# A change to a kernel

A Trainium2 kernel in raw Bass. Each change is traced through the code before it is run; then its result is given, and at the end why.

## The inputs

From the reference program:

~~~python
kernel_name = 'mk_macaron_d1_jaxref_r8_7f8258'
~~~

The reference program's inputs, by name, type and shape:

~~~text
L0_attn_x: float32 [8, 512, 128]
L0_attn_Wq: float32 [128, 1024]
L0_attn_Wk: float32 [128, 1024]
L0_attn_Wv: float32 [128, 1024]
L0_attn_Wo: float32 [1024, 128]
L0_ffn_gate_weight: float32 [32, 128]
L0_ffn_gate_bias: float32 [32]
L0_ffn_w_gate: float32 [32, 128, 64]
L0_ffn_w_up: float32 [32, 128, 64]
L0_ffn_w_down: float32 [32, 64, 128]
L0_ffn_shared_w_gate: float32 [128, 64]
L0_ffn_shared_w_up: float32 [128, 64]
L0_ffn_shared_w_down: float32 [64, 128]
L0_ffn_anchor_w_gate: float32 [16, 128, 32]
L0_ffn_anchor_w_up: float32 [16, 128, 32]
L0_ffn_anchor_w_down: float32 [16, 32, 128]
~~~

## The kernel

This version passes the check below. Parts that the changes do not touch are left out, as marked.

~~~python
from contextlib import ExitStack
import numpy as np
import concourse.bass as bass
from concourse import mybir
ALU = mybir.AluOpType
ACT = mybir.ActivationFunctionType
AX = mybir.AxisListType
F32 = mybir.dt.float32
F32R = mybir.dt.float32r
BF16 = mybir.dt.bfloat16
U32 = mybir.dt.uint32
P = 128
TB = 4
CH = TB * P
E, G, TOPK, MI = 32, 4, 6, 64
EG = E // G
L, AI = 16, 32
ROWS = 64
HT = (E * MI + L * AI + MI + P - 1) // P
H, DK = 16, 64
# ... lines 21 to 27 left out
GT = HT // CONV_GROUPS
def constants():
    ident = np.eye(P, dtype=np.float32)
    sel = np.zeros((P, HT, P), np.float32)
    for row in range(HT * P):
        if row < E * MI:
            src = row // MI
        elif row < E * MI + L * AI:
# ... lines 36 to 38 left out
        sel[src, row // P, row % P] = 1.0
        sel[ROWS + src, row // P, row % P] = 1.0
# ... lines 41 to 43 left out
    small = np.concatenate([ident, mask, iota.reshape(P, -1), tie.reshape(P, -1)], 1)
    return small.astype(np.float32), sel.reshape(P, -1)
def build(nc, x_in, wg_in, wu_in, wd_in, gate_in, bias_in, wqT_in, wkT_in, wvT_in, wo_in,
# ... lines 47 to 49 left out
    NC = T // CH
    HC = HT * P
    ctx = ExitStack()
    with ctx:
        def sb(name, shape, dt=F32):
            return ctx.enter_context(nc.sbuf_tensor(name, shape, dt))
# ... lines 56 to 58 left out
        ident = small[:, 0:P]
# ... lines 60 to 62 left out
        ident_bf, mask_bf = half[:, 0:P], half[:, P:2 * P]
        sel = sb("sel", [P, HC], F32R)
        gate_w = sb("gate_w", [P, E])
        bias = sb("bias", [P, E])
        wg = [sb(f"wg_{n}", [P, HC], F32R) for n in ("hi", "lo")]
        wu = [sb(f"wu_{n}", [P, HC], F32R) for n in ("hi", "lo")]
        wd = [sb(f"wd_{n}", [P, HC], F32R) for n in ("hi", "lo")]
# ... lines 70 to 72 left out
        mh = [sb(f"m_{n}", [P, H * P], F32R) for n in ("hi", "lo")]
# ... lines 74 to 76 left out
        mean_var = sb("mean_var", [P, TB, 2])
        mean = sb("mean", [P, NT])
        var_eps = sb("var_eps", [P, NT])
# ... lines 80 to 90 stand in the diff
        t2 = [sb(f"t2_{i}", [P, TB * G, 2]) for i in range(4)]
        t1 = [sb(f"t1_{i}", [P, TB * G, 1]) for i in range(4)]
        gscore = sb("gscore", [P, TB * G, 1])
# ... lines 94 to 104 left out
        wsum_e = sb("wsum_e", [P, TB, 1])
        wrec = sb("wrec", [P, TB, 1])
        wfac = sb("wfac", [P, TB, 1])
# ... lines 108 to 120 stand in the diff
        ffn_f = prob[:, :, :].rearrange("p a b -> p (a b)")
        silu = [ffn_f[:, i * CH:(i + 1) * CH] for i in (0, 1)]
        z = [ffn_f[:, i * CH:(i + 1) * CH] for i in (2, 3, 4)]
        NZ = 5
        pT_flat = [t[:, :, :].rearrange("p a b -> p (a b)") for t in pT]
# ... lines 126 to 132 stand in the diff
            gate_up_ps spread_ps silu_done gated_done z_done z_hi z_lo down_ps
            y_evac yT_ps x_added
            mb_ps mb_hi mb_lo zeroed
            a_xn a_xT_ps a_xT_sb a_xT_hi a_xT_lo a_xres a_xn_hi a_xn_lo
            yh_ps yh_hi yh_lo s_ps max_done exp_done rec_done norm_done
            pT_ps pT_hi pT_lo ctx_ps ctx_sb out_ps out_added stored""".split()
# ... lines 139 to 142 left out
        def f32(ap):
            return ap.bitcast(F32)
        def mm3(pe, o, w, m, start, stop):
# ... lines 146 to 151 stand in the diff
            return g * HT + (j - 1 if j > 1 else -j)
        def part_slot(j):
            return j % 4 if j < HT - 1 else 4
        def part_slot_free(g, j):
            return tiles(g, j) - (HT if j == HT - 1 else 4 if j > 3 else 5)
        ROUTE = 40
        def weight_heads(k):
            k %= H // TB
            return [(k // 2) * 2 * TB + 2 * i + k % 2 for i in range(TB)]
# ... lines 161 to 166 stand in the diff
                cols = slice(k * GT * P, (k + 1) * GT * P)
                for w, src in enumerate((wg_in, wu_in, wd_in)):
                    sp.dma_start(stage[:, k % 2, w, :], src[:, cols]).then_inc(w_loads[k], 16)
            sp.dma_start(small[:, :], small_in).then_inc(s["consts_loaded"], 16)
            sp.dma_start(gate_w[:, :], gate_in).then_inc(s["consts_loaded"], 16)
            sp.dma_start(bias[:, :], bias_in.partition_broadcast(P)).then_inc(s["consts_loaded"], 16)
            for c in range(NC):
                sp.dma_start(x[:, c * TB:(c + 1) * TB, :],
                             x_in[c * CH:(c + 1) * CH, :].rearrange("(t p) d -> p t d", p=P)) \
# ... lines 176 to 185 left out
            with sp.Fori(0, NC) as c:
                sp.wait_ge(s["x_added"], (c + NC) + 1)
                sp.dma_start(out[bass.ds(c * CH, CH), :].rearrange("(t p) d -> p t d", p=P),
                             x[:, bass.ds(c * TB, TB), :]).then_inc(s["stored"], 16)
            sp.wait_ge(s["stored"], 16 * NC)
        @block.tensor
        def _(pe):
            def to_columns(dst, src, n=TB):
                for t in range(n):
                    m = pe.transpose(dst[:, t * P:(t + 1) * P], src[:, t, :], ident)
                return m
            def prep_xT(g):
# ... lines 198 to 204 stand in the diff
                m.then_inc(s["logits_ps"], 1)
            def prep_cwT(g):
                pe.wait_ge(s["route"], (g + 1) * ROUTE)
# ... lines 208 to 231 stand in the diff
                c = slice(j * P, (j + 1) * P)
                mm3(pe, psY[:, :], [w[:, c] for w in wd], [zp[0][part_slot(j)], zp[1][part_slot(j)]],
                    j == 0, j == HT - 1).then_inc(s["down_ps"], 1)
            def post_yT(g):
                pe.wait_ge(s["y_evac"], g + 1)
                to_columns(psM, yT.rearrange("p (t d) -> p t d", t=TB)).then_inc(s["yT_ps"], 1)
            def ffn_chunk(g, first, last, setup=False):
                for j in range(HT):
# ... lines 240 to 242 left out
                    if j == 2 and not last:
                        prep_xT(g + 1)
                    if j == 4 and not last:
                        prep_logits(g + 1)
                    if j == 7 and not first:
                        if not last:
                            pe.wait_ge(s["sigmoid_done"], g + 2)
                        post_yT(g - 1)
                    if j == HT - 1 and not last:
# ... lines 252 to 255 left out
                        prep_cwT(g + 1)
# ... lines 257 to 260 left out
                    elif not first:
                        down(g - 1, HT - LAG + j, False)
            def ffn(g0):
                prep_xT(g0)
                prep_logits(g0)
                pe.wait_ge(s["sigmoid_done"], g0 + 1)
                prep_cwT(g0)
                if g0 == 0:
                    pe.wait_ge(s["sel_loaded"], 16)
                ffn_chunk(g0, True, False, setup=g0 == 0)
                with pe.Fori(g0 + 1, g0 + NC - 1) as g:
                    ffn_chunk(g, False, False)
                ffn_chunk(g0 + NC - 1, False, True)
                for j in range(HT - LAG, HT):
                    down(g0 + NC - 1, j, False)
                pe.wait_ge(s["x_added"], g0 + NC - 1)
                post_yT(g0 + NC - 1)
            def a_prep(b):
                pe.wait_ge(s["a_xn"], b + 1)
                to_columns(psYh, xn).then_inc(s["a_xT_ps"], 1)
# ... lines 281 to 311 stand in the diff
                for i, (kb, q) in enumerate(blocks):
                    o = q * (q + 1) // 2 * P + kb * P
                    m = pe.transpose(psPT[part][:, i * P:(i + 1) * P], prob[:, h % 2, o:o + P], ident)
                m.then_inc(s["pT_ps"], 1)
# ... lines 316 to 331 stand in the diff
                m = mm3(pe, psC[:, q0:CH], [t[:, kb, :] for t in xnp],
                        [t[:, h % 2, o:o + w] for t in pT], kb == 0, kb == 3)
                if kb == 3:
                    m.then_inc(s["ctx_ps"], 1)
            def head_out(b, h, first):
# ... lines 337 to 340 left out
                for t in range(TB):
                    m = pe.matmul(psO[:, t * P:(t + 1) * P], ctxT[:, h % 2, t * P:(t + 1) * P],
                                  bh[:, h * P:(h + 1) * P], start=(h == 0 and t == 0),
                                  stop=(h == H - 1 and t == TB - 1), skip_group_check=True)
                m.then_inc(s["out_ps"], 1)
            def attn_slot(b, sl, first, last):
                nxt = lambda k: (b, sl + k) if sl + k < H else (b + 1, sl + k - H)
                prv = lambda k: (b, sl - k) if sl >= k else (b - 1, sl - k + H)
                have_y = not (last and sl + 2 >= H)
                have_s = not (last and sl + 1 >= H)
# ... lines 351 to 384 stand in the diff
                    if k == 0:
                        pe.wait_ge(s["gated_done"], NC * HT)
                    if k > 1:
                        pe.wait_ge(s["mb_hi"], k - 1)
                        pe.wait_ge(s["mb_lo"], min(k - 1, H // TB))
                    for i in range(TB):
                        h = weight_heads(k)[i]
                        r = slice((h % 2) * DK, (h % 2) * DK + DK)
                        a, c = (0, 1) if k < H // TB else (2, 3)
                        m = pe.matmul(psG[k % 2][:, i * P:(i + 1) * P], attn_w[r, a, h // 2, :],
                                      attn_w[r, c, h // 2, :], start=True, stop=True,
                                      skip_group_check=True)
                    m.then_inc(s["mb_ps"], 1)
                pe.wait_ge(s["x_added"], NC)
                a_prep(0)
                pe.wait_ge(s["zeroed"], 1)
                pe.wait_ge(s["cw_const"], 1)
# ... lines 402 to 409 stand in the diff
                with pe.Fori(1, NC - 1) as b:
                    for sl in range(H):
                        attn_slot(b, sl, False, False)
                for sl in range(H):
                    attn_slot(NC - 1, sl, False, True)
                for kb in range(TB):
                    head_pv(NC - 1, H - 1, kb, False)
# ... lines 417 to 423 left out
        def _(act):
            def row_std(n):
                act.wait_ge(s["stat_bn"], n * NC)
# ... lines 427 to 449 stand in the diff
                    act.wait_ge(s["down_ps"], part_slot_free(g, j))
                nc.scalar.activation(zp[0][part_slot(j)], z[j % 3], ACT.Copy).then_inc(s["z_hi"], 1)
            def y_copy(g):
                act.wait_ge(s["down_ps"], tiles(g, HT - 1))
                nc.scalar.activation(yT, psY[:, :], ACT.Copy).then_inc(s["y_evac"], 1)
            def split_group_hi(k):
                act.wait_ge(w_loads[k], 48)
                c = slice(k * GT * P, (k + 1) * GT * P)
                for w, dst in enumerate((wg, wu, wd)):
                    nc.scalar.activation(dst[0][:, c], stage[:, k % 2, w, :], ACT.Copy) \
                        .then_inc(s["wsplit_hi"], 1)
            def ffn_chunk(g, first, last, setup=False):
                for j in range(HT):
                    if j == 3 and not last:
# ... lines 464 to 466 left out
                    if j == 5 and not last:
                        prep_sigmoid(g + 1)
                    act.wait_ge(s["gate_up_ps"], tiles(g, j))
                    if not (first and j < 2):
                        act.wait_ge(s["gated_done"], two_ago(g, j))
                    nc.scalar.activation(silu[j % 2], psG[j % 2][:, :], ACT.Silu) \
                        .then_inc(s["silu_done"], 1)
                    if j > 0:
                        z_hi(g, j - 1, first and (j - 1 < 4 or j == HT))
# ... lines 476 to 516 stand in the diff
                n = b * H + h
                act.wait_ge(s["pT_ps"], n * 3 + part + 1)
                if not early:
                    act.wait_ge(s["ctx_ps"], n - 1)
                o, w = ((0, 512), (640, 512), (1152, 256))[part]
                nc.scalar.activation(pT[0][:, h % 2, o:o + w], psPT[part][:, 0:w], ACT.Copy) \
                    .then_inc(s["pT_hi"], 1)
            def ctx_copy(b, h, early):
# ... lines 525 to 528 left out
                nc.scalar.activation(ctxT[:, h % 2, :], psC[:, :], ACT.Copy).then_inc(s["ctx_sb"], 1)
            def attn_slot(b, sl, first, last):
                nxt = lambda k: (b, sl + k) if sl + k < H else (b + 1, sl + k - H)
                prv = lambda k: (b, sl - k) if sl >= k else (b - 1, sl - k + H)
                have_y = not (last and sl + 2 >= H)
                have_s = not (last and sl + 1 >= H)
# ... lines 535 to 544 stand in the diff
                pT_hi(b, sl, 1, first and sl < 2)
# ... lines 546 to 558 stand in the diff
                    src = psG[k % 2][:, :].rearrange("p (j d) -> p j d", d=P)
                    if k < H // TB:
                        nc.scalar.activation(head_columns(mh[0], k), src, ACT.Copy,
                                             scale=float(DK) ** -0.5).then_inc(s["mb_hi"], 1)
                    else:
# ... lines 564 to 571 stand in the diff
                y_hi(0, 1, True)
                for sl in range(H):
                    attn_slot(0, sl, True, False)
                with act.Fori(1, NC - 1) as b:
# ... lines 576 to 589 left out
        def _(dve):
            def finish_std(n):
                k = (n - 1) * 5
                dve.wait_ge(s["stat_act"], n)
                nc.vector.reciprocal(rstd0[:, :], std[:, :]).then_inc(s["stat_dve"], 1)
                dve.wait_ge(s["stat_dve"], k + 1)
                nc.vector.tensor_tensor(newton[:, :], rstd0[:, :], rstd0[:, :], ALU.mult) \
                    .then_inc(s["stat_dve"], 1)
                dve.wait_ge(s["stat_dve"], k + 2)
                nc.vector.tensor_tensor(newton[:, :], newton[:, :], var_eps[:, :], ALU.mult) \
                    .then_inc(s["stat_dve"], 1)
                dve.wait_ge(s["stat_dve"], k + 3)
                nc.vector.tensor_scalar(newton[:, :], newton[:, :], -0.5, 1.5, ALU.mult, ALU.add) \
                    .then_inc(s["stat_dve"], 1)
                dve.wait_ge(s["stat_dve"], k + 4)
                nc.vector.tensor_tensor(rstd[:, :], rstd0[:, :], newton[:, :], ALU.mult) \
                    .then_inc(s["stat_dve"], 1)
                dve.wait_ge(s["stat_dve"], k + 5)
            def chunk_stats(c, k):
                nc.vector.tensor_copy(pace[:, :], ident[:, 0:1])
                for t in range(TB):
                    m = nc.vector.bn_stats(bn[:, t, :], x[:, bass.ds(c * TB + t, 1), :]
# ... lines 612 to 614 left out
                nc.vector.tensor_copy(pace[:, :], ident[:, 0:1])
# ... lines 616 to 619 left out
                nc.vector.tensor_copy(mean[:, bass.ds(c * TB, TB)], mean_var[:, :, 0])
                nc.vector.tensor_scalar(var_eps[:, bass.ds(c * TB, TB)], mean_var[:, :, 1],
                                        EPS, None, ALU.add).then_inc(s["stat_bn"], 1)
            def normalise(c, done):
                for t in range(TB):
                    m = nc.vector.tensor_scalar(
                        xn[:, t, :], x[:, bass.ds(c * TB + t, 1), :].rearrange("p a d -> p (a d)"),
                        mean[:, bass.ds(c * TB + t, 1)], rstd[:, bass.ds(c * TB + t, 1)],
                        ALU.subtract, ALU.mult)
                m.then_inc(s[done], 1)
            def split_group_lo(k):
                c = slice(k * GT * P, (k + 1) * GT * P)
                for w, dst in enumerate((wg, wu, wd)):
                    dve.wait_ge(s["wsplit_hi"], k * 3 + w + 1)
                    nc.vector.tensor_tensor(dst[1][:, c], stage[:, k % 2, w, :], f32(dst[0][:, c]),
                                            ALU.subtract).then_inc(s["wsplit_lo"], 1)
            def step(ins):
                ins.then_inc(s["route"], 1)
            tt = nc.vector.tensor_tensor
            def route_scores(g):
                dve.wait_ge(s["sigmoid_done"], g + 1)
                step(tt(sc[:, :, :], score[:, :, :], bias[:, :].unsqueeze(1).broadcast_to([P, TB, E]),
                        ALU.add))
                dve.wait_ge(s["route"], g * ROUTE + 1)
                v = sc[:, :, :].rearrange("p t (a b) -> p (t a) b", a=G)
                step(tt(t4[0][:, :, :], v[:, :, 0:4], v[:, :, 4:8], ALU.max))
                step(tt(t4[1][:, :, :], v[:, :, 0:4], v[:, :, 4:8], ALU.min))
            def route_top2(g):
                hi, lo = t4
                dve.wait_ge(s["route"], g * ROUTE + 3)
                step(tt(t2[0][:, :, :], hi[:, :, 0:2], hi[:, :, 2:4], ALU.max))
                step(tt(t2[1][:, :, :], hi[:, :, 0:2], hi[:, :, 2:4], ALU.min))
                step(tt(t2[2][:, :, :], lo[:, :, 0:2], lo[:, :, 2:4], ALU.max))
                dve.wait_ge(s["route"], g * ROUTE + 6)
                step(tt(t2[3][:, :, :], t2[1][:, :, :], t2[2][:, :, :], ALU.max))
            def route_group_score(g):
                hi, lo = t2[0], t2[3]
                dve.wait_ge(s["route"], g * ROUTE + 7)
                step(tt(t1[0][:, :, :], hi[:, :, 0:1], hi[:, :, 1:2], ALU.max))
                step(tt(t1[1][:, :, :], hi[:, :, 0:1], hi[:, :, 1:2], ALU.min))
                step(tt(t1[2][:, :, :], lo[:, :, 0:1], lo[:, :, 1:2], ALU.max))
                dve.wait_ge(s["route"], g * ROUTE + 10)
                step(tt(t1[3][:, :, :], t1[1][:, :, :], t1[2][:, :, :], ALU.max))
                dve.wait_ge(s["route"], g * ROUTE + 11)
                step(tt(gscore[:, :, :], t1[0][:, :, :], t1[3][:, :, :], ALU.add))
            def route_group_rank(g):
# ... lines 666 to 669 left out
                step(tt(gcmp[0][:, :, :, :], other, own, ALU.is_gt))
                step(tt(gcmp[1][:, :, :, :], other, own, ALU.is_equal))
                dve.wait_ge(s["route"], g * ROUTE + 14)
                step(tt(gcmp[2][:, :, :, :], gcmp[1][:, :, :, :], tie, ALU.mult))
                dve.wait_ge(s["route"], g * ROUTE + 15)
                step(tt(gcmp[1][:, :, :, :], gcmp[0][:, :, :, :], gcmp[2][:, :, :, :], ALU.add))
            def route_mask(g):
                dve.wait_ge(s["route"], g * ROUTE + 16)
                step(nc.vector.tensor_reduce(grank[:, :, 0], gcmp[1][:, :, :, :]
                                             .rearrange("p t a b -> p (t a) b"), AX.X, ALU.add))
                dve.wait_ge(s["route"], g * ROUTE + 17)
                step(nc.vector.tensor_scalar(gpen[:, :, :], grank[:, :, :], 1.5, NEG,
                                             ALU.is_gt, ALU.mult))
                dve.wait_ge(s["route"], g * ROUTE + 18)
                step(tt(masked[:, :, :].rearrange("p t (a b) -> p (t a) b", a=G),
                        sc[:, :, :].rearrange("p t (a b) -> p (t a) b", a=G),
                        gpen[:, :, :].broadcast_to([P, TB * G, EG]), ALU.add))
            def route_topk(g):
                dve.wait_ge(s["route"], g * ROUTE + 19)
                nc.vector.tensor_copy(pace[:, :], ident[:, 0:1])
                for t in range(TB):
                    step(nc.vector.max(top[:, t, :], masked[:, t, :]))
            def route_places(g):
                dve.wait_ge(s["route"], g * ROUTE + 23)
                nc.vector.tensor_copy(pace[:, :], ident[:, 0:1])
# ... lines 695 to 698 left out
            def route_onehot(g):
                dve.wait_ge(s["route"], g * ROUTE + 28)
                step(tt(onehot[:, :, :, :], iota.unsqueeze(1).broadcast_to([P, TB, E, TOPK]),
                        topf[:, :, 0:TOPK].unsqueeze(2).broadcast_to([P, TB, E, TOPK]),
                        ALU.is_equal))
            def route_chosen(g):
                dve.wait_ge(s["route"], g * ROUTE + 29)
                step(nc.vector.tensor_reduce(chosen[:, :, :], onehot[:, :, :, :], AX.X, ALU.add))
                step(tt(anch[:, :, :], onehot[:, :, 0:E:2, 0], onehot[:, :, 1:E:2, 0], ALU.add))
            def route_weights(g):
                dve.wait_ge(s["route"], g * ROUTE + 31)
                step(tt(wts[:, :, :], chosen[:, :, :], score[:, :, :], ALU.mult))
                step(nc.vector.tensor_scalar(cw[:, :, E:E + L], anch[:, :, :], 0.05, None, ALU.mult))
                dve.wait_ge(s["route"], g * ROUTE + 33)
                step(nc.vector.tensor_reduce(wsum[:, :, 0], wts[:, :, :], AX.X, ALU.add))
                dve.wait_ge(s["route"], g * ROUTE + 34)
                step(nc.vector.tensor_scalar(wsum_e[:, :, :], wsum[:, :, :], 1e-20, None, ALU.add))
            def route_scale(g):
                dve.wait_ge(s["route"], g * ROUTE + 35)
                step(nc.vector.reciprocal(wrec[:, :, :], wsum_e[:, :, :]))
                dve.wait_ge(s["route"], g * ROUTE + 36)
                step(nc.vector.tensor_scalar(wfac[:, :, :], wrec[:, :, :], 0.1, None, ALU.mult))
                dve.wait_ge(s["route"], g * ROUTE + 37)
                step(tt(cw[:, :, 0:E], wts[:, :, :], wfac[:, :, :].broadcast_to([P, TB, E]), ALU.mult))
            def route_parts(g, first):
# ... lines 724 to 726 left out
                step(nc.vector.tensor_copy(cw2[:, :, 0:ROWS].bitcast(F32R), cw[:, :, :]))
                dve.wait_ge(s["route"], g * ROUTE + 39)
                step(tt(cw2[:, :, ROWS:], cw[:, :, :], cw2[:, :, 0:ROWS], ALU.subtract))
# ... lines 730 to 740 stand in the diff
                dve.wait_ge(s["yT_ps"], g + 1)
                tt(xs, xs, psM[:, :].rearrange("p (t d) -> p t d", t=TB), ALU.add) \
                    .then_inc(s["x_added"], 1)
# ... lines 744 to 746 left out
            def ffn_chunk(g, g0, first, last, before):
                for j in range(HT):
                    if j == 0 and not last:
                        dve.wait_ge(s["xT_ps"], g + 1)
                        normalise(g + 1 - g0, "xn_ready")
                    dve.wait_ge(s["silu_done"], tiles(g, j))
                    if not (first and j < 3):
                        dve.wait_ge(s["z_lo"], tiles(g, j) - 3)
# ... lines 755 to 760 stand in the diff
                        route_parts(g + 1, False)
# ... lines 762 to 775 stand in the diff
                ffn_chunk(g0 + NC - 1, g0, False, True, before)
                add_y(g0 + NC - 1, before)
            def a_rows(b, first):
                if not first:
                    dve.wait_ge(s["a_xT_ps"], b)
                    dve.wait_ge(s["a_xn_lo"], b)
                normalise(b, "a_xn")
# ... lines 783 to 794 stand in the diff
                    dve.wait_ge(s["ctx_ps"], b * H)
                nc.vector.tensor_copy(xnp[0][:, :, :], xn[:, :, :]).then_inc(s["a_xn_hi"], 1)
                dve.wait_ge(s["a_xn_hi"], b + 1)
                tt(xnp[1][:, :, :], xn[:, :, :], f32(xnp[0][:, :, :]), ALU.subtract) \
                    .then_inc(s["a_xn_lo"], 1)
            def y_lo(b, h):
                n = b * H + h
                dve.wait_ge(s["yh_hi"], n + 1)
                tt(yh[1][:, h % 2, :], psYh[:, :], f32(yh[0][:, h % 2, :]), ALU.subtract) \
# ... lines 804 to 811 stand in the diff
                dve.wait_ge(s["pT_hi"], n * 3 + part + 1)
# ... lines 813 to 828 stand in the diff
                xs = x[:, bass.ds(b * TB, TB), :]
                tt(xs, xs, psO[:, :].rearrange("p (t d) -> p t d", t=TB), ALU.add) \
                    .then_inc(s["out_added"], 1)
                dve.wait_ge(s["out_added"], b + 1)
                chunk_stats(b, b + 2 * NC)
            def attn_slot(b, sl, first, last):
                nxt = lambda k: (b, sl + k) if sl + k < H else (b + 1, sl + k - H)
                have_y = not (last and sl + 2 >= H)
# ... lines 837 to 864 stand in the diff
                    nc.vector.scalar_tensor_tensor(
                        out=head_columns(mh[1], k),
                        in0=psG[k % 2][:, :].rearrange("p (j d) -> p j d", d=P),
                        scalar=float(DK) ** -0.5, in1=f32(head_columns(mh[0], k)),
                        op0=ALU.mult, op1=ALU.subtract).then_inc(s["mb_lo"], 1)
                dve.wait_ge(s["down_ps"], NC * HT)
                for t in pT:
                    m = nc.vector.memset(t[:, :, 512:640].bitcast(F32), 0.0)
# ... lines 873 to 884 stand in the diff
                with dve.Fori(1, NC - 1) as b:
                    for sl in range(H):
                        attn_slot(b, sl, False, False)
# ... lines 888 to 890 left out
            dve.wait_ge(s["consts_loaded"], 48)
# ... lines 892 to 903 left out
            finish_std(3)
            ffn(NC, None)
# ... lines 906 to 919 stand in the diff
           L0_ffn_anchor_w_down):
    import concourse.bacc as bacc
    from concourse.bass_utils import run_bass_kernel_spmd
    x = np.asarray(L0_attn_x)
    B, S, D = x.shape
    def hidden_columns(experts, anchors, shared):
        parts = [np.asarray(w).transpose(1, 0, 2).reshape(D, -1) for w in (experts, anchors)]
        parts.append(np.asarray(shared))
        w = np.zeros((D, HT * P), np.float32)
        w[:, :sum(p.shape[1] for p in parts)] = np.concatenate(parts, 1)
        return w
    down = np.zeros((HT * P, D), np.float32)
# ... lines 932 to 935 left out
    small, sel = constants()
    arrays = {
# ... lines 938 to 940 left out
        "w_down": down.reshape(HT, P, D).transpose(1, 0, 2).reshape(P, HT * D),
# ... lines 942 to 947 left out
        "small": small, "sel": sel,
# ... lines 949 to 957 left out
~~~

## The check

Each version is built for the chip and then run in the instruction-level simulator with its race detector on. The run must end, and the outputs must be finite and agree with the reference within bounds. A version can fail by a data race, a semaphore race, a deadlock, NaN or inf, wrong values, a read of memory that it has not written, or a refusal by the build. The simulator fills memory that was never written with NaN and refuses most reads of bytes that still belong to an earlier tile. The race detector takes semaphore waits and drains, with what follows from them, as order. Queue order serves between TensorE's matmuls and transposes, except in the row-tile case below; on another engine it does not order a compute instruction's write after an earlier compute instruction's read, whatever the distance. It also counts as data races, when nothing orders them, two engines on one PSUM bank and 32-partition quadrant, reads included; two matmuls from different row tiles of one tiling mode into one bank and quadrant; and two Pool instructions in which different Q7 cores both read or both write the same 16 partitions, the cores being counted from each operand's start partition. A wait on an engine's compute instruction covers its earlier compute instructions. Most reads of SBUF or PSUM bytes last written under another tensor's name are refused, padding included.

## Change 1, to the kernel above

~~~diff
--- before.py
+++ after.py
@@ -80,11 +80,11 @@
         std = sb("std", [P, NT])
         rstd0 = sb("rstd0", [P, NT])
         newton = sb("newton", [P, NT])
+        pool_pace = sb("pool_pace", [P, 2 * TB])
         pace = sb("pace", [P, 1])
         rstd = sb("rstd", [P, NT])
         xn = sb("xn", [P, TB, P])
-        xT = sb("xT", [P, CH])
-        xTp = [sb(f"xT_{n}", [P, CH], F32R) for n in ("hi", "lo")]
+        xT_parts = [sb(f"xT_{n}", [P, 2 * CH], F32R) for n in ("hi", "lo")]
         score = sb("score", [P, TB, E])
         sc = sb("sc", [P, TB, E])
         t4 = [sb(f"t4_{i}", [P, TB * G, 4]) for i in range(2)]
@@ -108,13 +108,14 @@
         anch = sb("anch", [P, TB, L])
         cw = sb("cw", [P, TB, ROWS])
         cw2 = sb("cw2", [P, TB, 2 * ROWS])
-        cwT = sb("cwT", [P, CH], F32R)
         prob = sb("prob", [P, 2, PW])
         pT = [sb(f"pT_{n}", [P, 2, PT_W], F32R) for n in ("hi", "lo")]
         yh = [sb(f"y_{n}", [P, 2, CH], F32R) for n in ("hi", "lo")]
-        xnp = [sb(f"xn_{n}", [P, TB, P], F32R) for n in ("hi", "lo")]
+        row_parts = sb("row_parts", [P, 2, TB, P], F32R)
+        xnp = [row_parts[:, i, :, :] for i in (0, 1)]
         ctxT = sb("ctxT", [P, 2, CH])
-        yT = ctxT[:, 0, :]
+        yT, xT = ctxT[:, 0, :], ctxT[:, 1, :]
+        cwT_ring = row_parts[:, :, :, :].rearrange("p a b c -> p (a b c)")
         nmax = sb("nmax", [P, 2, TB])
         rsum = sb("rsum", [P, 2, TB])
         rrec = sb("rrec", [P, 2, TB])
@@ -126,7 +127,7 @@
         zp = [[t[:, i * CH:(i + 1) * CH] for i in range(NZ)] for t in pT_flat]
         bank = [ctx.enter_context(nc.psum_tensor(f"bank{i}", [P, 512], F32)) for i in range(8)]
         psG, psU, psW, psY, psM = bank[0:2], bank[2:4], bank[4:6], bank[6], bank[7]
-        psS, psPT, psYh, psC, psO = bank[0:2], bank[2:5], bank[5], bank[6], bank[7]
+        psS, psPT, psYh, psC, psO = bank[0:3], [bank[3], bank[4], bank[3]], bank[5], bank[6], bank[7]
         names = """consts_loaded sel_loaded attn_w_loaded
             wsplit_hi wsplit_lo stat_dve stat_act stat_rows stat_bn cw_const
             xn_ready xT_ps xT_sb logits_ps sigmoid_done route cwT_ps cwT_sb xT_hi xT_lo
@@ -146,6 +147,10 @@
             pe.matmul(o, w[0], m[0], start=start, stop=False, skip_group_check=True)
             pe.matmul(o, w[0], m[1], start=False, stop=False, skip_group_check=True)
             return pe.matmul(o, w[1], m[0], start=False, stop=stop, skip_group_check=True)
+        def of_chunk(ring, c, o=0, w=CH):
+            if isinstance(c, int):
+                return ring[:, (c % 2) * CH + o:(c % 2) * CH + o + w]
+            return ring[:, bass.ds((c % 2) * CH + o, w)]
         def tiles(g, j):
             return g * HT + j + 1
         def two_ago(g, j):
@@ -161,6 +166,9 @@
         def head_columns(t, k):
             h = weight_heads(k)[0]
             return t[:, :].rearrange("p (j two d) -> p j two d", two=2, d=P)[:, h // 2:h // 2 + TB, h % 2, :]
+        def scores_of(qb):
+            o = 2 * P if qb == 0 else 0
+            return psS[(2, 2, 1, 0)[qb]][:, o:o + (qb + 1) * P]
         @block.sync
         def _(sp):
             def load_group(sp, k):
@@ -198,7 +206,7 @@
                 pe.wait_ge(s["xn_ready"], g + 1)
                 to_columns(psM, xn).then_inc(s["xT_ps"], 1)
             def prep_logits(g):
-                pe.wait_ge(s["xT_sb"], g + 1)
+                pe.wait_ge(s["xT_hi"], g + 1)
                 for t in range(TB):
                     m = pe.matmul(psM[:, t * E:(t + 1) * E], xT[:, t * P:(t + 1) * P], gate_w[:, :],
                                   start=True, stop=True, skip_group_check=True)
@@ -208,24 +216,22 @@
                 to_columns(psM, cw2).then_inc(s["cwT_ps"], 1)
             def gate_up(g, j, first):
                 if j == 0:
-                    pe.wait_ge(s["xT_hi"], g + 1)
                     pe.wait_ge(s["xT_lo"], g + 1)
                 if not (first and j < 2):
-                    pe.wait_ge(s["silu_done"], two_ago(g, j))
                     pe.wait_ge(s["gated_done"], two_ago(g, j))
                 c = slice(j * P, (j + 1) * P)
-                mm3(pe, psG[j % 2][:, :], [w[:, c] for w in wg], [t[:, :] for t in xTp], True, True)
-                mm3(pe, psU[j % 2][:, :], [w[:, c] for w in wu], [t[:, :] for t in xTp], True, True) \
+                xp = [of_chunk(t, g) for t in xT_parts]
+                mm3(pe, psG[j % 2][:, :], [w[:, c] for w in wg], xp, True, True)
+                mm3(pe, psU[j % 2][:, :], [w[:, c] for w in wu], xp, True, True) \
                     .then_inc(s["gate_up_ps"], 1)
             def spread(g, j, first):
                 if j == 0:
                     pe.wait_ge(s["cwT_sb"], g + 1)
                 if not (first and j < 2):
                     pe.wait_ge(s["z_done"], two_ago(g, j))
-                pe.matmul(psW[j % 2][:, :], sel[:, j * P:(j + 1) * P], cwT[:, :],
+                pe.matmul(psW[j % 2][:, :], sel[:, j * P:(j + 1) * P], of_chunk(cwT_ring, g),
                           start=True, stop=True).then_inc(s["spread_ps"], 1)
             def down(g, j, first):
-                pe.wait_ge(s["z_hi"], tiles(g, j))
                 pe.wait_ge(s["z_lo"], tiles(g, j))
                 if j == 0 and not first:
                     pe.wait_ge(s["y_evac"], g)
@@ -281,31 +287,35 @@
             def head_y(b, h):
                 n = b * H + h
                 if h == 0:
-                    pe.wait_ge(s["a_xT_hi"], b + 1)
                     pe.wait_ge(s["a_xT_lo"], b + 1)
-                else:
+                if not (isinstance(b, int) and n == 0):
                     pe.wait_ge(s["yh_lo"], n)
                 c = slice(h * P, (h + 1) * P)
-                mm3(pe, psYh[:, :], [w[:, c] for w in mh], [t[:, :] for t in xTp], True, True) \
-                    .then_inc(s["yh_ps"], 1)
-            def head_scores(b, h, qb, first):
-                n = b * H + h
-                pe.wait_ge(s["yh_hi"], n + 1)
-                pe.wait_ge(s["yh_lo"], n + 1)
-                if not (first and h == 0 and qb > 1):
-                    pe.wait_ge(s["exp_done"], n * TB + (TB - 1 - qb) - 1)
-                w = max(2, qb + 1) * P
-                ps = psS[qb % 2]
-                q = slice(qb * P, (qb + 1) * P)
-                mm3(pe, ps[:, 0:w], [t[:, h % 2, q] for t in yh], [t[:, 0:w] for t in xTp], True, False)
-                pe.matmul(ps[:, q], ident_bf, mask_bf, start=False, stop=True,
-                          skip_group_check=True).then_inc(s["s_ps"], 1)
+                mm3(pe, psYh[:, :], [w[:, c] for w in mh], [of_chunk(t, b) for t in xT_parts],
+                    True, True).then_inc(s["yh_ps"], 1)
+            def head_scores(b, h, u, first):
+                n = b * H + h
+                if u == 0:
+                    pe.wait_ge(s["yh_lo"], n + 1)
+                if not (first and h == 0):
+                    pe.wait_ge(s["exp_done"], (n - 1) * TB + (1, 2, 4)[u])
+                for qb in ((3,), (2,), (1, 0))[u]:
+                    w = max(2, qb + 1) * P
+                    o = 2 * P if qb == 0 else 0
+                    q = slice(qb * P, (qb + 1) * P)
+                    mm3(pe, psS[u][:, o:o + w], [t[:, h % 2, q] for t in yh],
+                        [of_chunk(t, b, 0, w) for t in xT_parts], True, False)
+                    m = pe.matmul(psS[u][:, o + qb * P:o + (qb + 1) * P], ident_bf, mask_bf,
+                                  start=False, stop=True, skip_group_check=True)
+                m.then_inc(s["s_ps"], 1)
             def head_probT(b, h, part, first):
                 n = b * H + h
-                pe.wait_ge(s["norm_done"], n * TB + TB)
-                if not (first and h == 0):
-                    pe.wait_ge(s["pT_hi"], (n - 1) * 3 + part + 1)
-                    pe.wait_ge(s["pT_lo"], (n - 1) * 3 + part + 1)
+                if part == 0:
+                    pe.wait_ge(s["norm_done"], n * TB + TB)
+                if part == 2:
+                    pe.wait_ge(s["pT_lo"], n * 3 + 1)
+                elif not (first and h == 0):
+                    pe.wait_ge(s["pT_lo"], (n - 1) * 3 + (3 if part == 0 else 2))
                 blocks = [[(0, q) for q in range(TB)],
                           [(3, 3)] + [(1, q) for q in range(1, TB)],
                           [(2, q) for q in range(2, TB)]][part]
@@ -316,16 +326,11 @@
             def head_pv(b, h, kb, first):
                 n = b * H + h
                 if kb == 0:
-                    pe.wait_ge(s["pT_hi"], n * 3 + 1)
-                    pe.wait_ge(s["pT_lo"], n * 3 + 1)
+                    pe.wait_ge(s["pT_lo"], n * 3 + 3)
                     if h == 0:
-                        pe.wait_ge(s["a_xn_hi"], b + 1)
                         pe.wait_ge(s["a_xn_lo"], b + 1)
                     if not (first and h == 0):
                         pe.wait_ge(s["ctx_sb"], n)
-                else:
-                    pe.wait_ge(s["pT_hi"], n * 3 + (2 if kb == 1 else 3))
-                    pe.wait_ge(s["pT_lo"], n * 3 + (2 if kb == 1 else 3))
                 q0 = min(kb, TB - 2) * P
                 o = KB_OFF[kb] - (P if kb == 3 else 0)
                 w = CH - q0
@@ -351,34 +356,30 @@
                 have_v = not (first and sl < 1)
                 have_o = not (first and sl < 2)
                 if have_s:
-                    head_scores(*nxt(1), 3, False)
-                if sl == 11 and not last:
-                    pe.wait_ge(s["a_xT_sb"], b + 2)
-                if have_y and sl + 2 != H:
+                    head_scores(*nxt(1), 0, False)
+                if sl == 9 and not last:
+                    pe.wait_ge(s["a_xT_lo"], b + 2)
+                if have_y:
                     head_y(*nxt(2))
+                head_probT(b, sl, 0, first)
                 if have_v:
                     head_pv(*prv(1), 0, first and sl < 2)
-                if sl == 10 and not last:
-                    pe.wait_ge(s["yh_lo"], b * H + 13)
-                    a_prep(b + 1)
-                head_probT(b, sl, 0, first)
-                if have_s:
-                    head_scores(*nxt(1), 2, False)
+                if have_s:
+                    head_scores(*nxt(1), 1, False)
                 head_probT(b, sl, 1, first)
                 if have_v:
                     head_pv(*prv(1), 1, first)
                 if have_s:
-                    head_scores(*nxt(1), 1, False)
+                    head_scores(*nxt(1), 2, False)
                 head_probT(b, sl, 2, first)
-                if have_s:
-                    head_scores(*nxt(1), 0, False)
+                if sl == 8 and not last:
+                    pe.wait_ge(s["yh_lo"], b * H + 11)
+                    a_prep(b + 1)
                 if have_v:
                     head_pv(*prv(1), 2, first)
                     head_pv(*prv(1), 3, first)
                 if have_o:
                     head_out(*prv(2), first and sl - 2 < H)
-                if have_y and sl + 2 == H:
-                    head_y(*nxt(2))
             def attention():
                 pe.wait_ge(s["attn_w_loaded"], 64)
                 for k in range(2 * H // TB):
@@ -402,8 +403,8 @@
                 pe.wait_ge(s["mb_hi"], 2 * H // TB)
                 pe.wait_ge(s["mb_lo"], H // TB)
                 head_y(0, 0)
-                for qb in (3, 2, 1, 0):
-                    head_scores(0, 0, qb, True)
+                for u in range(3):
+                    head_scores(0, 0, u, True)
                 head_y(0, 1)
                 for sl in range(H):
                     attn_slot(0, sl, True, False)
@@ -427,23 +428,19 @@
                 nc.scalar.activation(std[:, :], var_eps[:, :], ACT.Sqrt).then_inc(s["stat_act"], 1)
             def prep_copy(g):
                 act.wait_ge(s["xT_ps"], g + 1)
-                nc.scalar.activation(xT[:, :], psM[:, :], ACT.Copy).then_inc(s["xT_sb"], 1)
+                nc.scalar.activation(xT, psM[:, :], ACT.Copy).then_inc(s["xT_sb"], 1)
+                nc.scalar.activation(of_chunk(xT_parts[0], g), psM[:, :], ACT.Copy) \
+                    .then_inc(s["xT_hi"], 1)
             def prep_sigmoid(g, first=False):
                 act.wait_ge(s["logits_ps"], g + 1)
                 if not first:
                     act.wait_ge(s["route"], g * ROUTE)
                 nc.scalar.activation(score[:, :, :].rearrange("p t e -> p (t e)"), psM[:, 0:TB * E],
                                      ACT.Sigmoid).then_inc(s["sigmoid_done"], 1)
-            def prep_parts(g, first):
-                if not first:
-                    act.wait_ge(s["gate_up_ps"], g * HT)
-                else:
-                    act.wait_ge(s["xT_sb"], g + 1)
-                nc.scalar.activation(xTp[0][:, :], xT[:, :], ACT.Copy).then_inc(s["xT_hi"], 1)
-                if not first:
-                    act.wait_ge(s["spread_ps"], g * HT)
+            def prep_cwT(g):
                 act.wait_ge(s["cwT_ps"], g + 1)
-                nc.scalar.activation(cwT[:, :], psM[:, :], ACT.Copy).then_inc(s["cwT_sb"], 1)
+                nc.scalar.activation(of_chunk(cwT_ring, g), psM[:, :], ACT.Copy) \
+                    .then_inc(s["cwT_sb"], 1)
             def z_hi(g, j, early):
                 act.wait_ge(s["z_done"], tiles(g, j))
                 if not early:
@@ -476,41 +473,35 @@
                     elif not first:
                         z_hi(g - 1, HT - 1, False)
                 if not last:
-                    prep_parts(g + 1, False)
+                    prep_cwT(g + 1)
             def ffn(g0):
                 prep_copy(g0)
                 prep_sigmoid(g0, g0 == 0)
-                prep_parts(g0, True)
+                prep_cwT(g0)
                 ffn_chunk(g0, True, False)
                 with act.Fori(g0 + 1, g0 + NC - 1) as g:
                     ffn_chunk(g, False, False)
                 ffn_chunk(g0 + NC - 1, False, True)
                 z_hi(g0 + NC - 1, HT - 1, False)
                 y_copy(g0 + NC - 1)
-            def a_copy(b):
+            def a_xT_high(b):
                 act.wait_ge(s["a_xT_ps"], b + 1)
-                nc.scalar.activation(xT[:, :], psYh[:, :], ACT.Copy).then_inc(s["a_xT_sb"], 1)
-            def a_parts(b, first):
-                if not first:
-                    act.wait_ge(s["s_ps"], b * H * TB)
-                    act.wait_ge(s["yh_ps"], b * H)
-                else:
-                    act.wait_ge(s["a_xT_sb"], b + 1)
-                nc.scalar.activation(xTp[0][:, :], xT[:, :], ACT.Copy).then_inc(s["a_xT_hi"], 1)
+                nc.scalar.activation(of_chunk(xT_parts[0], b), psYh[:, :], ACT.Copy) \
+                    .then_inc(s["a_xT_hi"], 1)
             def y_hi(b, h, early):
                 n = b * H + h
                 act.wait_ge(s["yh_ps"], n + 1)
                 if not early:
-                    act.wait_ge(s["s_ps"], (n - 1) * TB)
+                    act.wait_ge(s["s_ps"], (n - 1) * 3)
                 nc.scalar.activation(yh[0][:, h % 2, :], psYh[:, :], ACT.Copy).then_inc(s["yh_hi"], 1)
             def exp(b, h, qb, early):
                 n = b * H + h
-                act.wait_ge(s["max_done"], n * TB + TB - qb)
+                act.wait_ge(s["max_done"], n * TB + (4, 4, 2, 1)[qb])
                 if not early:
                     act.wait_ge(s["pT_ps"], (n - 1) * 3)
                 o = qb * (qb + 1) // 2 * P
                 w = (qb + 1) * P
-                nc.scalar.activation(prob[:, h % 2, o:o + w], psS[qb % 2][:, 0:w], ACT.Exp,
+                nc.scalar.activation(prob[:, h % 2, o:o + w], scores_of(qb), ACT.Exp,
                                      bias=nmax[:, h % 2, qb:qb + 1],
                                      accum_out=rsum[:, h % 2, qb:qb + 1]).then_inc(s["exp_done"], 1)
             def pT_hi(b, h, part, early):
@@ -535,10 +526,8 @@
                 early = first and sl < 1
                 if have_s:
                     exp(*nxt(1), 3, early)
-                if have_y and sl + 2 != H:
+                if have_y:
                     y_hi(*nxt(2), False)
-                if sl == 10 and not last:
-                    a_copy(b + 1)
                 pT_hi(b, sl, 0, first and sl < 2)
                 if have_s:
                     exp(*nxt(1), 2, early)
@@ -546,13 +535,11 @@
                 if have_s:
                     exp(*nxt(1), 1, early)
                     exp(*nxt(1), 0, early)
+                if sl == 8 and not last:
+                    a_xT_high(b + 1)
                 pT_hi(b, sl, 2, first and sl < 2)
-                if have_y and sl + 2 == H:
-                    a_parts(b + 1, False)
                 if not (first and sl < 1):
                     ctx_copy(*prv(1), first and sl < 3)
-                if have_y and sl + 2 == H:
-                    y_hi(*nxt(2), False)
             def attention():
                 for k in range(2 * H // TB):
                     act.wait_ge(s["mb_ps"], k + 1)
@@ -564,8 +551,7 @@
                         nc.scalar.activation(head_columns(bh, k), src, ACT.Copy) \
                             .then_inc(s["mb_hi"], 1)
                 row_std(2)
-                a_copy(0)
-                a_parts(0, True)
+                a_xT_high(0)
                 y_hi(0, 0, True)
                 for qb in (3, 2, 1, 0):
                     exp(0, 0, qb, True)
@@ -730,11 +716,10 @@
             ROUTING = {7: route_scores, 8: route_top2, 9: route_group_score, 10: route_group_rank,
                        11: route_mask, 12: route_topk, 13: route_places, 14: route_onehot,
                        15: route_chosen, 16: route_weights, 17: route_scale}
-            def xT_low(g, first=False):
-                if not first:
-                    dve.wait_ge(s["gate_up_ps"], g * HT)
+            def xT_low(g):
                 dve.wait_ge(s["xT_hi"], g + 1)
-                tt(xTp[1][:, :], xT[:, :], f32(xTp[0][:, :]), ALU.subtract).then_inc(s["xT_lo"], 1)
+                tt(of_chunk(xT_parts[1], g), xT, f32(of_chunk(xT_parts[0], g)), ALU.subtract) \
+                    .then_inc(s["xT_lo"], 1)
             def add_y(g, stats_before):
                 c = g if stats_before is not None else g - NC
                 xs = x[:, bass.ds(c * TB, TB), :]
@@ -755,6 +740,8 @@
                     tt(z[j % 3], psU[j % 2][:, :], silu[j % 2], ALU.mult).then_inc(s["gated_done"], 1)
                     if j == 9 and not first:
                         add_y(g - 1, before)
+                    if j == 5 and not last:
+                        xT_low(g + 1)
                     if j in ROUTING and not last:
                         ROUTING[j](g + 1)
                     if j == 18 and not last:
@@ -762,14 +749,12 @@
                     dve.wait_ge(s["gated_done"], tiles(g, j))
                     dve.wait_ge(s["spread_ps"], tiles(g, j))
                     tt(z[j % 3], z[j % 3], psW[j % 2][:, :], ALU.mult).then_inc(s["z_done"], 1)
-                if not last:
-                    xT_low(g + 1)
             def ffn(g0, before):
                 normalise(0, "xn_ready")
                 for k in ROUTING:
                     ROUTING[k](g0)
                 route_parts(g0, g0 == 0)
-                xT_low(g0, g0 == 0)
+                xT_low(g0)
                 ffn_chunk(g0, g0, True, False, before)
                 with dve.Fori(g0 + 1, g0 + NC - 1) as g:
                     ffn_chunk(g, g0, False, False, before)
@@ -783,12 +768,9 @@
                 dve.wait_ge(s["a_xn"], b + 1)
                 xs = x[:, bass.ds(b * TB, TB), :]
                 tt(xs, xs, xn[:, :, :], ALU.add).then_inc(s["a_xres"], 1)
-            def a_xT_low(b, first):
-                if not first:
-                    dve.wait_ge(s["yh_ps"], b * H)
-                    dve.wait_ge(s["s_ps"], b * H * TB)
+            def a_xT_low(b):
                 dve.wait_ge(s["a_xT_hi"], b + 1)
-                tt(xTp[1][:, :], xT[:, :], f32(xTp[0][:, :]), ALU.subtract) \
+                tt(of_chunk(xT_parts[1], b), psYh[:, :], f32(of_chunk(xT_parts[0], b)), ALU.subtract) \
                     .then_inc(s["a_xT_lo"], 1)
             def a_row_parts(b, first):
                 if not first:
@@ -804,8 +786,8 @@
                     .then_inc(s["yh_lo"], 1)
             def row_max(b, h, qb):
                 n = b * H + h
-                dve.wait_ge(s["s_ps"], n * TB + TB - qb)
-                nc.vector.tensor_reduce(nmax[:, h % 2, qb:qb + 1], psS[qb % 2][:, 0:(qb + 1) * P],
+                dve.wait_ge(s["s_ps"], n * 3 + (3, 3, 2, 1)[qb])
+                nc.vector.tensor_reduce(nmax[:, h % 2, qb:qb + 1], scores_of(qb),
                                         AX.X, ALU.max, negate=True).then_inc(s["max_done"], 1)
             def pT_lo(b, h, part):
                 n = b * H + h
@@ -813,16 +795,11 @@
                 o, w = ((0, 512), (640, 512), (1152, 256))[part]
                 tt(pT[1][:, h % 2, o:o + w], psPT[part][:, 0:w], f32(pT[0][:, h % 2, o:o + w]),
                    ALU.subtract).then_inc(s["pT_lo"], 1)
-            def norm(b, h):
-                n = b * H + h
-                dve.wait_ge(s["exp_done"], n * TB + TB)
-                nc.vector.reciprocal(rrec[:, h % 2, :], rsum[:, h % 2, :]).then_inc(s["rec_done"], 1)
-                dve.wait_ge(s["rec_done"], n + 1)
-                for qb in (3, 2, 1, 0):
-                    o = qb * (qb + 1) // 2 * P
-                    p = prob[:, h % 2, o:o + (qb + 1) * P]
-                    nc.vector.tensor_scalar(p, p, rrec[:, h % 2, qb:qb + 1], None, ALU.mult) \
-                        .then_inc(s["norm_done"], 1)
+            def row_rec(b, h, qb):
+                n = b * H + h
+                dve.wait_ge(s["exp_done"], n * TB + TB - qb)
+                nc.vector.reciprocal(rrec[:, h % 2, qb:qb + 1], rsum[:, h % 2, qb:qb + 1]) \
+                    .then_inc(s["rec_done"], 1)
             def add_out(b):
                 dve.wait_ge(s["out_ps"], b * H + H)
                 dve.wait_ge(s["a_xres"], b + 1)
@@ -837,28 +814,30 @@
                 have_s = not (last and sl + 1 >= H)
                 if have_s:
                     row_max(*nxt(1), 3)
-                if have_y and sl + 2 != H:
+                if have_y:
                     y_lo(*nxt(2))
+                if have_s:
+                    row_rec(*nxt(1), 3)
+                pT_lo(b, sl, 0)
+                if have_s:
+                    row_max(*nxt(1), 2)
+                pT_lo(b, sl, 1)
+                if have_s:
+                    row_rec(*nxt(1), 2)
+                    row_max(*nxt(1), 1)
+                    row_max(*nxt(1), 0)
                 if sl == 2 and not first:
                     add_out(b - 1)
-                if sl == 8 and not last:
+                if sl == 6 and not last:
                     a_rows(b + 1, False)
-                pT_lo(b, sl, 0)
-                if have_s:
-                    row_max(*nxt(1), 2)
-                pT_lo(b, sl, 1)
-                if have_s:
-                    row_max(*nxt(1), 1)
-                    row_max(*nxt(1), 0)
-                pT_lo(b, sl, 2)
-                if have_y and sl + 2 == H:
-                    a_xT_low(b + 1, False)
                 if sl == 0 and not first:
                     a_row_parts(b, False)
-                if have_s:
-                    norm(*nxt(1))
-                if have_y and sl + 2 == H:
-                    y_lo(*nxt(2))
+                if sl == 8 and not last:
+                    a_xT_low(b + 1)
+                pT_lo(b, sl, 2)
+                if have_s:
+                    row_rec(*nxt(1), 1)
+                    row_rec(*nxt(1), 0)
             def attention():
                 for k in range(H // TB):
                     dve.wait_ge(s["mb_hi"], k + 1)
@@ -873,12 +852,13 @@
                 m.then_inc(s["zeroed"], 1)
                 finish_std(2)
                 a_rows(0, True)
-                a_xT_low(0, True)
+                a_xT_low(0)
                 a_row_parts(0, True)
                 y_lo(0, 0)
                 for qb in (3, 2, 1, 0):
                     row_max(0, 0, qb)
-                norm(0, 0)
+                for qb in (3, 2, 1, 0):
+                    row_rec(0, 0, qb)
                 y_lo(0, 1)
                 for sl in range(H):
                     attn_slot(0, sl, True, False)
@@ -906,14 +886,29 @@
         @block.gpsimd
         def _(pool):
             pool.dma_start(sel[:, :], sel_in).then_inc(s["sel_loaded"], 16)
+            pool.wait_ge(s["consts_loaded"], 48)
             def z_low(g, j):
                 pool.wait_ge(s["z_hi"], tiles(g, j))
                 nc.gpsimd.tensor_tensor(zp[1][part_slot(j)], z[j % 3], f32(zp[0][part_slot(j)]),
                                         ALU.subtract).then_inc(s["z_lo"], 1)
-            for g0 in (0, NC):
-                with pool.Fori(g0, g0 + NC) as g:
-                    for j in range(HT):
-                        z_low(g, j)
+            def norm(n, par):
+                for qb in (3, 2, 1, 0):
+                    pool.wait_ge(s["rec_done"], (2 * n + par) * TB + TB - qb)
+                    k = par * TB + qb
+                    nc.gpsimd.tensor_tensor(pool_pace[:, k:k + 1], ident[:, 0:1], ident[:, 0:1], ALU.add)
+                    o = qb * (qb + 1) // 2 * P
+                    p = prob[:, par, o:o + (qb + 1) * P]
+                    nc.gpsimd.tensor_scalar(p, p, rrec[:, par, qb:qb + 1], 1.0, ALU.mult, ALU.mult) \
+                        .then_inc(s["norm_done"], 1)
+            with pool.Fori(0, NC) as g:
+                for j in range(HT):
+                    z_low(g, j)
+            with pool.Fori(0, NC * H // 2) as n:
+                norm(n, 0)
+                norm(n, 1)
+            with pool.Fori(NC, 2 * NC) as g:
+                for j in range(HT):
+                    z_low(g, j)
 def kernel(L0_attn_x, L0_attn_Wq, L0_attn_Wk, L0_attn_Wv, L0_attn_Wo, L0_ffn_gate_weight,
            L0_ffn_gate_bias, L0_ffn_w_gate, L0_ffn_w_up, L0_ffn_w_down, L0_ffn_shared_w_gate,
            L0_ffn_shared_w_up, L0_ffn_shared_w_down, L0_ffn_anchor_w_gate, L0_ffn_anchor_w_up,
~~~

### Trace

1. Hunks in order.
 - Buffers: `pool_pace` [P,8] is new. `xT_parts` (two halves of 512 columns) replaces `xTp`. `xT` becomes `ctxT[:,1,:]`. `cwT` and `xnp` both lie in `row_parts`.
 - Banks: psS = 0,1,2; psPT = 3,4,3; psYh 5, psC 6, psO 7.
 - Helpers `of_chunk` and `scores_of`.
 - PE: FFN waits thinned; head_y, head_scores (three units u), head_probT and head_pv waits changed; slot order changed, with a_prep at sl 8.
 - ACT: xT_hi taken from psM, prep_cwT, a_xT_high, exp waits.
 - DVE: xT_low at j==5, a_xT_low, row_max, row_rec, new slot order.
 - Pool: norm moves here between two z_low loops.

2. Space and views. xT parts grow 4096 B; the old xT and cwT leave, 2048 B each; pool_pace adds 32 B. `row_parts` equals the two old xn tensors. Net +32 B. `row_parts` is F32R, and flattening `a b c` is contiguous, so each of_chunk slice is 512 columns. The register form `(c % 2) * CH` feeds `bass.ds`, which the kernel already uses on x. Modulo on a loop value is builder behaviour that the printed lines do not settle.

3. FFN, xT. ACT writes xT, then `of_chunk(xT_parts[0], g)`, both from psM. PE logits overwrite psM after `wait_ge(s["xT_hi"], g + 1)`, whose increment belongs to the second ACT instruction and so covers both reads and the xT write. Can prep_copy(g+1) at j=3 overwrite xT before xT_low(g) has read it? xT_low(g) sits on DVE at j=5 of chunk g-1, and gate_up(g,0) waits `xT_lo`. ACT has waited gate_up_ps of chunk g. Closed. For g=0, xT_low(0) precedes gate_up(0,0) through the same wait.

4. The ring. xT_hi(g+1) overwrites the slot of g-1. ACT at j=3 of chunk g has waited gate_up_ps g*HT+3, so every gate_up(g-1) is done. DVE at j=5 has waited silu_done, which follows gate_up_ps. For cwT, ACT reaches prep_cwT(g+1) at the end of chunk g, after z_hi calls that waited z_done, and z_done follows spread_ps past all of chunk g-1. The dropped spread wait is covered.

5. Removed PE waits. `gated_done` follows `silu_done` on DVE, so ACT's read of psG is ordered. `z_lo` on Pool follows `z_hi`. Likewise yh_lo follows yh_hi, pT_lo follows pT_hi, and a_xn_lo follows a_xn_hi.

6. Aliases at the phase changes. a_row_parts(0) writes row_parts after DVE waited `down_ps` NC*HT; each down is in PE order with the spreads and depends on them through z_lo. In the second FFN, prep_cwT(NC) waits cwT_ps NC+1, which PE issues after all head_pv. prep_copy(NC) waits xT_ps NC+1, which comes after the last head_out read of ctxT[:,1]. The bytes stay under the names row_parts and ctxT. In attention, ctx_copy into ctxT[:,1] comes long after the last xT_low.

7. Score banks. u=0 writes bank 0 (qb3, 512 columns), u=1 bank 1 (qb2, 384), u=2 bank 2: qb1 at 0:256, then qb0 at 256:512. The start for qb0 clears the bank's bits but, by the Trainium skill's PSUM page, not the data; the qb1 group including its mask matmul is already finished. The qb0 mask lands at 256:384, and scores_of(0) reads exactly that.
 Do ACT and DVE meet on bank 2? row_max order is 3,2,1,0, so max_done reads +1,+2,+3,+4. `(4, 4, 2, 1)[qb]` makes both exp(1) and exp(0) wait for +4, after both DVE reads. The next head's u waits exp_done (n-1)*4 + 1,2,4, matching exp order 3,2,1,0. No collision. s_ps is 3 per head: row_max waits +1,+2,+3,+3, and y_hi's `(n - 1) * 3` covers heads through n-2.

8. psPT. Bank 3 carries parts 0 and 2. Part 2 waits pT_lo n*3+1, so part 0 has been read by ACT and DVE. Part 0 of the next head waits (n-1)*3+3, and part 1 waits (n-1)*3+2 for bank 4. For head 0, bank 3 was psU[1]; `gated_done` NC*HT closes it. Bank 4 was psW[0]; x_added NC on DVE comes after all z_done.

9. psYh. For b=0, slot 8: head_y(10), then PE waits yh_lo 11 (heads 0..10), then a_prep(1). ACT waits a_xT_ps 2, DVE waits a_xT_hi 2, and slot 9 waits a_xT_lo 2 before head_y(11). The ring slot 1 written here has its old FFN readers finished. For middle b, slot (b+1)%2 was read by chunk b-1's scores; ACT and DVE are past those through max_done and s_ps. head_y(0,0) skips yh_lo but waits a_xT_lo 1, covering DVE's psYh read.

10. Norm on Pool. norm(n,par) waits rec_done (2n+par)*4+1..4 for qb 3..0, and row_rec increments in that order after exp_done in the same order. Head 0 gives 1,2,3,4; head 17 (n=8, par=1) gives 69..72; the last head ends at NC*H*4. PE waits norm_done n*4+4. All operands are SBUF, and rrec is a [P,1] scalar.
 Can row_rec(n) overwrite rrec while norm(n-2) reads? exp(n) waited pT_ps (n-1)*3, thus probT(n-2), which waited norm_done. That closes rrec, rsum and prob reuse together. nmax reuse is closed by row_rec's exp_done waits on DVE. pool_pace column par*4+qb returns two heads later behind the same chain. ident is covered by Pool's consts_loaded 48.
 Pool's second z_low loop begins after norm in queue; its own z_hi wait orders its operands, and ACT's z_hi had waited ctx_ps over head_pv's readers of pT.

11. Deadlock, middle slot with head n current. PE: scores0(n+1), head_y(n+2), probT0, pv0(n-1), scores1, probT1, pv1, scores2, probT2, pv2, pv3, out. ACT: exp3, y_hi, pT_hi0, exp2, pT_hi1, exp1, exp0, pT_hi2, ctx. DVE: max3, y_lo, rec3, pT_lo0, max2, pT_lo1, rec2, max1, max0, pT_lo2, rec1, rec0. probT0 needs norm(n), whose rec values came last slot. pv0(n-1) needs pT_lo (n-1)*3+3, also last slot. probT2 needs pT_lo0, issued before DVE could block on anything from it. All edges go forward.
 Slot 0: a_row_parts(b) now precedes pT_lo(·,2) and waits ctx_ps b*H, from pv3 of (b-1,15) at the end of PE's slot 0. PE gets there needing only pT_lo0 of this slot, not pT_lo2. No cycle. Slot 2: add_out waits head_out from slot 1; fine. Slot 8: a_xT_high precedes pT_hi2, but a_prep needs neither pT_hi2 nor pT_lo2.

12. xn. a_rows(b+1) at slot 6 waits a_xT_ps b+1 and a_xn_lo b+1; a_row_parts(b) ran in slot 0. a_prep(b+1) at slot 8 waits a_xn b+2. PE's psO guard before head_out lies in left-out lines, but the order add_out(b-1) in slot 2 before head_out(b,0) is unchanged.

13. Weighing. No count, bank or alias fails. The riskiest new access is Pool's in-place write of prob between exp and the transposes; `pe.wait_ge(s["norm_done"], n * TB + TB)` and exp's pT_ps wait close it. The remaining doubt is register modulo in operand offsets. A pass is expected.

Verdict before the run: it passes the check (chance of passing: 84 in 100).

### Result

The version passed the check.

## Why change 1 passed

A near version failed with a data race:

~~~text
PsumBankConflict: PSUM bank conflict (core 0): PE WRITE(bank7) and the earlier Activation READ(bank7) both use PSUM bank 7, partitions 0-31, and nothing orders them: the earlier instruction is Activation instruction #12 and engine PE is only synchronized with Activation instructions through #11.
Prior Instruction I-5216 : ACT Activation out=[dt.float32r@xT_hi_set:[[1024, 128], [1, 512]]] in=[dt.float32@bank7_set:[[512, 128], [1, 512]], 0, 1, 0] func=ActivationFunctionType.Copy  update:S[s_xT_hi]++1
[cut]
~~~

From that version to this one (the hunks that bear on the fault; 9 others are left out):

~~~diff
--- before.py
+++ after.py
@@ -207,5 +207,5 @@
                 to_columns(psM, xn).then_inc(s["xT_ps"], 1)
             def prep_logits(g):
-                pe.wait_ge(s["xT_sb"], g + 1)
+                pe.wait_ge(s["xT_hi"], g + 1)
                 for t in range(TB):
                     m = pe.matmul(psM[:, t * E:(t + 1) * E], xT[:, t * P:(t + 1) * P], gate_w[:, :],
~~~

The place most easily broken is `prep_copy`. Before the change its only psM read was the copy into xT, since `xT_hi` was made from xT in SBUF, so `xT_sb` was enough for PE. Now a second ACT instruction, the copy into `of_chunk(xT_parts[0], g)`, also reads psM, which is bank 7. PE next writes logits into the same bank. `prep_logits` therefore has `pe.wait_ge(s["xT_hi"], g + 1)`, whose increment sits on that second copy; by the check's text a wait on a compute instruction covers the engine's earlier compute instructions, so the first copy and the xT write are ordered too.

The near version kept `pe.wait_ge(s["xT_sb"], g + 1)`. Its message names exactly the second copy: an Activation writing `xT_hi_set`, reading bank 7, updating `s_xT_hi`, as Activation instruction #12, with PE synchronised only through #11. The PE writer is not printed; it is likely a `prep_logits` matmul.

The deciding rule is in the check and the message: two engines on one bank and quadrant need an order, reads included. The Trainium skill's PSUM page gives the same rule for the chip, where a collision raises an error and can return wrong data.

The trace in hindsight. The forecast was right. Step 3 decided it: the awaited increment "belongs to the second ACT instruction and so covers both reads". Step 13 ranked Pool's write of prob as riskiest, while the run that failed broke at step 3's place.
Step 10's "ACT's z_hi had waited ctx_ps" is not a wait in `z_hi` itself: the printed `z_hi` waits `z_done` and, unless early, `down_ps`; ACT's `ctx_ps` waits come earlier, in attention. The order over head_pv also comes through z_done, spread_ps and PE's own queue.
Steps 3 and 4 rest on left-out lines for placing prep_copy at j=3; step 12 leaves the psO guard there too. Step 2's doubt about `(c % 2) * CH` with a loop value is settled for the build and simulator by the pass.

To carry over. When a change adds a second PSUM read after the one whose semaphore guards the bank's next write, check that the writer's wait covers the last of those reads.
